# A change to a kernel

A Trainium2 kernel in Tile for eight cores. Each change is traced through the code before it is run; then its result is given, and at the end why.

## The inputs

From the reference program:

~~~python
kernel_name = 'mk_pixart_resid_d1_seqx_r4_f05788'
~~~

The reference program's inputs, by name, type and shape, before any split over the cores:

~~~text
x: bfloat16 [2, 1024, 256]
cond_1024: bfloat16 [2, 256]
ctx_1024: bfloat16 [2, 154, 256]
L0_xcond_q_mu: bfloat16 [1, 1, 256]
L0_xcond_q_logsig: bfloat16 [1, 1, 256]
L0_xcond_lnkv_g: bfloat16 [256]
L0_xcond_lnkv_b: bfloat16 [256]
L0_xcond_lnq_g: bfloat16 [256]
L0_xcond_lnq_b: bfloat16 [256]
L0_xcond_lnm_g: bfloat16 [256]
L0_xcond_lnm_b: bfloat16 [256]
L0_xcond_lnp_g: bfloat16 [256]
L0_xcond_lnp_b: bfloat16 [256]
L0_xcond_wk: bfloat16 [256, 256]
L0_xcond_bk: bfloat16 [256]
L0_xcond_wv: bfloat16 [256, 256]
L0_xcond_bv: bfloat16 [256]
L0_xcond_wq: bfloat16 [256, 256]
L0_xcond_bq: bfloat16 [256]
L0_xcond_wu: bfloat16 [256, 256]
L0_xcond_bu: bfloat16 [256]
L0_xcond_w1: bfloat16 [256, 256]
L0_xcond_b1: bfloat16 [256]
L0_xcond_w2: bfloat16 [256, 256]
L0_xcond_b2: bfloat16 [256]
L0_ffn_gate_w: bfloat16 [32, 256]
L0_ffn_gate_bias: bfloat16 [32]
L0_ffn_w_gate: bfloat16 [32, 128, 256]
L0_ffn_w_up: bfloat16 [32, 128, 256]
L0_ffn_w_down: bfloat16 [32, 256, 128]
L0_ffn_sh_gate: bfloat16 [256, 256]
L0_ffn_sh_up: bfloat16 [256, 256]
L0_ffn_sh_down: bfloat16 [256, 256]
~~~

## The kernel

This version passes the check below.

~~~python
import numpy as np
import concourse.bass as bass
from concourse import mybir
from concourse.masks import make_identity
BF = mybir.dt.bfloat16
F32 = mybir.dt.float32
FR = mybir.dt.float32r
AF = mybir.ActivationFunctionType
OP = mybir.AluOpType
AX = mybir.AxisListType
ALL = [list(range(8))]
NP = 77
LNEXP, GELU = "natural_log_exp_and_others", "gelu_and_others"
def input_shard_spec():
    e = ("core_a", "core_b", "hbm")
    return {
        "x": ("core_a", ("core_b", "hbm"), None),
        "cond_1024": ("core_a", None),
        "ctx_1024": ("core_a", None, None),
        "L0_ffn_w_gate": (e, None, None),
        "L0_ffn_w_up": (e, None, None),
        "L0_ffn_w_down": (e, None, None),
    }
def kernel(tc, ins, outs):
    nc = tc.nc
    V, A, G, T, S = nc.vector, nc.scalar, nc.gpsimd, nc.tensor, nc.sync
    out = outs[0]
    X = lambda n: ins["L0_xcond_" + n].ap()
    W = lambda n: ins["L0_ffn_" + n].ap()
    with tc.sbuf_pool(name="per", bufs=1) as P, tc.sbuf_pool(name="wk", bufs=2) as K, \
            tc.psum_pool(name="ps", bufs=2) as Q:
        every = [P.tile([128, 8, 768], BF, name=f"every{e}") for e in range(4)]
        stx = [P.tile([128, 8, 4], F32, name=f"stx{t}") for t in range(3)]
        yall = [P.tile([128, 8, 256], BF, name=f"yall{j}") for j in range(2)]
        with tc.collective(replica_groups=ALL, sems=9,
                           shared_outs=[t[:] for t in every + stx + yall]) as cc:
            ET = mybir.EngineType
            with tc.manual_schedule(engines={ET.Activation}):
                with tc.manual_schedule(engines={ET.PE, ET.DVE}):
                    r = body(tc, nc, V, A, G, T, S, ins, out, X, W, P, K, Q, every, stx, yall, cc)
                ffn(tc, nc, V, A, G, T, S, out, P, K, every, yall, cc, *r)
def body(tc, nc, V, A, G, T, S, ins, out, X, W, P, K, Q, every, stx, yall, cc):
    pid = V.partition_id()
    off = nc.s_assert_le((pid >> 2) << 2, 4)
    def bank(tag, shape, dt=F32):
        return Q.tile(shape, dt, tag=tag, name=tag)
    raw = {}
    def vec(eng, t, i, n):
        eng.dma_start(out=t[i:i + 1, :], in_=X(n).unsqueeze(0))
    def mat(eng, name, src):
        t = P.tile([128, 2, 256], BF, name="raw_" + name)
        eng.dma_start(out=t[:], in_=src.rearrange("(c p) j -> p c j", p=128))
        raw[name] = t
    def bcast(eng, name, src):
        t = P.tile([128, src.shape[-1]], BF, name="bc_" + name)
        eng.dma_start(out=t[:], in_=src.partition_broadcast(128))
        return t
    ctx = P.tile([NP, 2, 256], BF, name="ctx")
    S.dma_start(out=ctx[:], in_=ins["ctx_1024"].ap()[0].rearrange("(p j) d -> p j d", j=2))
    x = P.tile([128, 2, 256], BF, name="x")
    A.dma_start(out=x[:], in_=ins["x"].ap()[0].rearrange("(p j) d -> p j d", j=2))
    VN = [["lnkv_g", "lnkv_b"], ["bk", "bv"], ["lnm_g", "lnm_b", "b1"]]
    vecs = [P.tile([len(v), 256], BF, name=f"vecs{i}") for i, v in enumerate(VN)]
    for i, n in enumerate(VN[0]):
        vec(S, vecs[0], i, n)
    ls_b = bcast(S, "ls", X("q_logsig")[0, 0])
    mat(S, "wk", X("wk"))
    mat(S, "wq", X("wq"))
    mu_b = bcast(S, "mu", X("q_mu")[0, 0])
    for i, n in enumerate(VN[1]):
        vec(S, vecs[1], i, n)
    lq_b = bcast(S, "lq", X("lnq_g"))
    mat(S, "wv", X("wv"))
    mat(S, "wu", X("wu"))
    idf = P.tile([128, 128], F32, name="idf")
    make_identity(nc, idf[:])
    for i, n in enumerate(VN[2]):
        vec(G, vecs[2], i, n)
    rows = P.tile([1, 3, 256], BF, name="rows")
    G.dma_start(out=rows[:, 0], in_=X("bu").unsqueeze(0))
    G.dma_start(out=rows[:, 1], in_=X("b2").unsqueeze(0))
    G.dma_start(out=rows[:, 2], in_=ins["cond_1024"].ap())
    mat(S, "w1", X("w1"))
    mat(S, "w2", X("w2"))
    wnat = P.tile([128, 4, 768], BF, name="wnat")
    S.dma_start(out=wnat[:, :, 0:256], in_=W("w_gate").rearrange("e i h -> i e h"))
    S.dma_start(out=wnat[:, :, 256:512], in_=W("w_up").rearrange("e i h -> i e h"))
    for c in range(2):
        S.dma_start(
            out=wnat[:, :, 512 + c * 128:640 + c * 128],
            in_=W("w_down")[:, c * 128:(c + 1) * 128, :].rearrange("e h i -> h e i"))
    gp_b = bcast(S, "gp", X("lnp_g"))
    bp_b = bcast(S, "bp", X("lnp_b"))
    gwn = P.tile([32, 256], BF, name="gwn")
    S.dma_start(out=gwn[:], in_=W("gate_w"))
    gb_b = bcast(S, "gb", W("gate_bias"))
    mat(S, "shg", W("sh_gate"))
    mat(S, "shu", W("sh_up"))
    mat(S, "shd", W("sh_down"))
    A.preload_act_table_set(LNEXP)
    one77 = P.tile([128, 128], F32, name="one77")
    V.memset(one77[:], 1.0)
    onesr = P.tile([1, 128], FR, name="onesr")
    V.tensor_copy(out=onesr[:], in_=one77[:1])
    eps77 = P.tile([NP, 128], FR, name="eps77")
    V.tensor_scalar(out=eps77[:], in0=one77[:NP], scalar1=1e-8, scalar2=None, op0=OP.mult)
    mean_r = P.tile([128, 128], FR, name="mean_r")
    V.tensor_scalar(out=mean_r[:], in0=one77[:], scalar1=1.0 / 256, scalar2=None, op0=OP.mult)
    mhalf = P.tile([128, 1], F32, name="mhalf")
    V.memset(mhalf[:], -0.5)
    epst = P.tile([128, 1], F32, name="epst")
    V.memset(epst[:], 1e-5)
    stl = [P.tile([128, 4], F32, name=f"st{t}") for t in range(3)]
    for t in stl:
        V.memset(t[:], 0.0)
    VU = P.tile([NP, 2, 258], FR, name="VU")
    for m in range(2):
        V.tensor_copy(out=VU[:, m, 256:258], in_=one77[:NP, 0:2])
    idb = P.tile([128, 128], BF, name="idb")
    V.tensor_copy(out=idb[:], in_=idf[:])
    tie = P.tile([128, 32], F32, name="tie")
    G.iota(tie[:], pattern=[[1, 32]], base=0, channel_multiplier=0, allow_small_or_imprecise_dtypes=True)
    G.tensor_scalar(out=tie[:], in0=tie[:], scalar1=-1e-30, scalar2=None, op0=OP.mult)
    def rsq(src, np_, name, scale=1.0):
        n = src.shape[1]
        l = K.tile([128, n], F32, name=name + "l")
        r = K.tile([128, n], F32, name=name + "r")
        A.activation(out=l[:np_], in_=src, func=AF.Ln, bias=epst[:np_], scale=scale)
        A.activation(out=r[:np_], in_=l[:np_], func=AF.Exp, scale=-0.5)
        return r
    def bn(s, np_, name):
        st = K.tile([128, 6], F32, name=name + "st")
        V.bn_stats(out=st[:np_], in_=s)
        return st
    def agg(st, np_, name):
        mv = K.tile([128, 2], F32, name=name + "mv")
        V.bn_aggr(out=mv[:np_], in_=st[:np_])
        return mv
    def mstat(s, name):
        return agg(bn(s, 128, name), 128, name)
    J = range(2)
    cst = [bn(ctx[:, j], NP, f"lc{j}") for j in J]
    cmv = [agg(cst[j], NP, f"lc{j}") for j in J]
    cr_ = [rsq(cmv[j][:NP, 1:2], NP, f"lc{j}") for j in J]
    E_b = P.tile([128, 256], F32, name="E_b")
    A.activation(out=E_b[:], in_=ls_b[:], func=AF.Exp)
    xst = [bn(x[:, j], 128, f"lx{j}") for j in J]
    zc = [P.tile([NP, 256], F32, name=f"zc{j}") for j in J]
    for j in J:
        V.tensor_scalar(out=zc[j][:], in0=ctx[:, j], scalar1=cmv[j][:NP, 0:1], scalar2=cr_[j][:NP],
                        op0=OP.subtract, op1=OP.mult)
    xmv = [agg(xst[j], 128, f"lx{j}") for j in J]
    xr = [rsq(xmv[j][:, 1:2], 128, f"lx{j}") for j in J]
    wr = {}
    def conv(name):
        t = P.tile([128, 2, 256], FR, name="r_" + name)
        A.copy(out=t[:], in_=raw[name][:])
        wr[name] = t
    vcol = [P.tile([128, 2, len(v)], F32, name=f"vcol{i}") for i, v in enumerate(VN)]
    def columns(i):
        n = len(VN[i])
        vps = bank("O", [128, 2, 4], BF)
        for c in range(2):
            T.transpose(vps[:, c, 0:n], vecs[i][:, c * 128:(c + 1) * 128], idb[:n, :n])
        V.tensor_copy(out=vcol[i][:], in_=vps[:, :, 0:n])
    def col(n, c):
        i = [i for i in range(3) if n in VN[i]][0]
        k = VN[i].index(n)
        return vcol[i][:, c, k:k + 1]
    columns(0)
    N2 = 2 * NP
    xps = [bank("B", [128, 2, NP]) for c in range(2)]
    for c in range(2):
        for j in J:
            T.transpose(xps[c][:, j], zc[j][:, c * 128:(c + 1) * 128], idf[:NP, :NP])
    a0 = []
    for j in J:
        a = K.tile([128, 256], F32, name=f"a{j}")
        V.scalar_tensor_tensor(out=a[:], in0=x[:, j], scalar=xmv[j][:, 0:1], in1=E_b[:], op0=OP.subtract, op1=OP.mult)
        a0.append(a)
    conv("wk")
    xinT = P.tile([128, 2, N2], FR, name="xinT")
    V.tensor_scalar(out=xinT[:, 0], in0=xps[0][:].rearrange("p j n -> p (j n)"),
                    scalar1=col("lnkv_g", 0), scalar2=col("lnkv_b", 0), op0=OP.mult, op1=OP.add)
    A.activation(out=xinT[:, 1], in_=xps[1][:].rearrange("p j n -> p (j n)"), func=AF.Identity,
                 scale=col("lnkv_g", 1), bias=col("lnkv_b", 1))
    s = [None, None]
    for j in J:
        s[j] = K.tile([128, 256], F32, name=f"s{j}")
        V.scalar_tensor_tensor(out=s[j][:], in0=a0[j][:], scalar=xr[j][:], in1=mu_b[:], op0=OP.mult, op1=OP.add)
    wqp = bank("C", [128, 2, 256], BF)
    for c in range(2):
        for d in range(2):
            T.transpose(wqp[:, c, d * 128:(d + 1) * 128], raw["wq"][:, d, c * 128:(c + 1) * 128], idb[:])
    columns(1)
    kps = [bank("O", [128, N2]) for o in range(2)]
    for o in range(2):
        for c in range(2):
            T.matmul(kps[o][:], lhsT=wr["wk"][:, c, o * 128:(o + 1) * 128], rhs=xinT[:, c],
                     start=(c == 0), stop=(c == 1))
    wqg = P.tile([128, 2, 256], F32, name="wqg")
    wqs = P.tile([128, 2], F32, name="wqs")
    wqT = P.tile([128, 2, 256], FR, name="wqT")
    for c in range(2):
        V.tensor_tensor_reduce(out=wqg[:, c], in0=wqp[:, c], in1=lq_b[:], scale=16.0, scalar=0.0,
                               op0=OP.mult, op1=OP.add, accum_out=wqs[:, c:c + 1])
    V.tensor_scalar(out=wqs[:], in0=wqs[:], scalar1=-1.0 / 256, scalar2=None, op0=OP.mult)
    for c in range(2):
        A.activation(out=wqT[:, c], in_=wqg[:, c], func=AF.Identity, bias=wqs[:, c:c + 1], scale=1.0)
    kT = P.tile([128, 2, N2], FR, name="kT")
    A.activation(out=kT[:, 0], in_=kps[0][:], func=AF.Identity, bias=col("bk", 0), scale=1.0)
    V.tensor_scalar(out=kT[:, 1], in0=kps[1][:], scalar1=col("bk", 1), scalar2=None, op0=OP.add)
    class Stage:
        pass
    def stage_a(logits):
        g = Stage()
        g.Rb = K.tile([128, 256], F32, name="Rb")
        g.sT = [K.tile([128, 2, 128], FR, name=f"sT{j}") for j in J]
        g.mvs = [mstat(s[j][:], f"lq{j}") for j in J]
        sp = [flip(bank, T, s[j], idf) for j in J]
        rr = []
        for j in J:
            A.copy(out=g.sT[j][:], in_=sp[j][:])
            rr.append(rsq(g.mvs[j][:, 1:2], 128, f"lq{j}"))
        rp = []
        logits(g, [(0, 0), (0, 1)])
        rp.append(spread(bank, T, rr[0], idf))
        logits(g, [(1, 0)])
        rp.append(spread(bank, T, rr[1], idf))
        logits(g, [(1, 1)])
        for j in J:
            A.copy(out=g.Rb[:, j * 128:(j + 1) * 128], in_=rp[j][:])
        return g
    ga = stage_a(lambda g, l: None)
    conv("wv")
    Am = P.tile([128, 2, N2], FR, name="Am")
    aps = [bank("C", [128, N2]) for o in range(2)]
    for o in range(2):
        for c in range(2):
            T.matmul(aps[o][:], lhsT=wqT[:, c, o * 128:(o + 1) * 128], rhs=kT[:, c], start=(c == 0), stop=(c == 1))
    V.tensor_copy(out=Am[:, 0], in_=aps[0][:])
    A.copy(out=Am[:, 1], in_=aps[1][:])
    def center(dst, src, np_, name, eng):
        mv = agg(bn(src, np_, name), np_, name)
        eng.tensor_scalar(out=dst, in0=src, scalar1=mv[:np_, 0:1], scalar2=None, op0=OP.subtract)
    w1g = P.tile([128, 2, 256], FR, name="w1g")
    b1p = P.tile([128, 2], F32, name="b1p")
    wuc = P.tile([128, 2, 256], FR, name="wuc")
    w2c = P.tile([128, 2, 256], FR, name="w2c")
    crow = P.tile([1, 2, 256], FR, name="crow")
    def prep_values():
        for c in range(2):
            center(wuc[:, c], raw["wu"][:, c], 128, f"wu{c}", V)
        cr = P.tile([1, 2, 256], F32, name="cr")
        V.tensor_tensor(out=cr[:, 1], in0=rows[:, 1], in1=rows[:, 2], op=OP.add)
        center(crow[:, 0], rows[:, 0], 1, "cr0", V)
        center(crow[:, 1], cr[:, 1], 1, "cr1", V)
        vT = P.tile([128, 2, N2], FR, name="vT")
        vps = [bank("C", [128, N2]) for o in range(2)]
        for o in range(2):
            for c in range(2):
                T.matmul(vps[o][:], lhsT=wr["wv"][:, c, o * 128:(o + 1) * 128], rhs=xinT[:, c],
                         start=(c == 0), stop=(c == 1))
        for o in range(2):
            A.activation(out=vT[:, o], in_=vps[o][:], func=AF.Identity, bias=col("bv", o), scale=1.0)
        for m in range(2):
            ps = bank("O", [NP, 256])
            T.matmul(ps[:], lhsT=onesr[:, :NP], rhs=crow[:, 0], start=True, stop=False)
            for c in range(2):
                T.matmul(ps[:], lhsT=vT[:, c, m * NP:(m + 1) * NP], rhs=wuc[:, c], start=False, stop=(c == 1))
            A.copy(out=VU[:, m, 0:256], in_=ps[:])
    def prep_mlp():
        for c in range(2):
            center(w2c[:, c], raw["w2"][:, c], 128, f"w2{c}", V)
        columns(2)
        w1u = P.tile([128, 2, 256], FR, name="w1u")
        for c in range(2):
            A.activation(out=w1u[:, c], in_=raw["w1"][:, c], func=AF.Copy, scale=col("lnm_g", c))
        mp = bank("O", [128, 256])
        for c in range(2):
            T.matmul(mp[:], lhsT=mean_r[:], rhs=w1u[:, c], start=(c == 0), stop=(c == 1))
        for c in range(2):
            V.tensor_tensor(out=w1g[:, c], in0=w1u[:, c], in1=mp[:], op=OP.subtract)
        lmb = P.tile([128, 2], BF, name="lmb")
        V.tensor_copy(out=lmb[:], in_=vcol[2][:, :, 1])
        bps = bank("O", [128, 2])
        for o in range(2):
            for c in range(2):
                T.matmul(bps[:, o:o + 1], lhsT=raw["w1"][:, c, o * 128:(o + 1) * 128], rhs=lmb[:, c:c + 1],
                         start=(c == 0), stop=(c == 1))
        V.tensor_tensor(out=b1p[:], in0=bps[:], in1=vcol[2][:, :, 2], op=OP.add)
    sh = P.tile([128, 3, 2, 256], BF, name="sh")
    gwT = P.tile([128, 2, 32], BF, name="gwT")
    Bx = [P.tile([128, 256], F32, name=f"Bx{j}") for j in range(2)]
    def expert_in(e):
        tp = bank("O", [128, 768], BF)
        for b in range(6):
            T.transpose(tp[:, b * 128:(b + 1) * 128], wnat[:, e, b * 128:(b + 1) * 128], idb[:])
        return tp
    def expert_out(e, tp):
        mine = P.tile([128, 768], BF, name=f"mine{e}")
        A.copy(out=mine[:], in_=tp[:])
        cc.remote_dma_broadcast_einops(every[e][:], mine[:], remote_sem=cc.sems[e], repeat="R p f -> S p R f")
        cc.wait_inc(cc.sems[e], 16, acquire=[every[e][:]])
    def shared_in(i):
        tp = bank("O", [128, 2, 256], BF)
        for c in range(2):
            for o in range(2):
                T.transpose(tp[:, c, o * 128:(o + 1) * 128], raw[["shg", "shu", "shd"][i]][:, o, c * 128:(c + 1) * 128],
                            idb[:])
        return tp
    def shared_out(i, tp):
        A.copy(out=sh[:, i], in_=tp[:])
    def gate_in():
        gps = bank("O", [128, 2, 32], BF)
        for c in range(2):
            T.transpose(gps[:, c], gwn[:, c * 128:(c + 1) * 128], idb[:32, :32])
        return gps
    def warm(n):
        ps = bank("A", [128, 512])
        for _ in range(n):
            T.matmul(ps[:], lhsT=idb[:], rhs=raw["wk"][:].rearrange("p c j -> p (c j)"), start=True, stop=True)
    def attention():
        for t in range(3):
            nms = []
            lg = [bank("B", [NP, 256]) for m in range(2)]
            def logits(g, l):
                for j, m in l:
                    for c in range(2):
                        T.matmul(lg[m][:, j * 128:(j + 1) * 128], lhsT=Am[:, c, m * NP:(m + 1) * NP],
                                 rhs=g.sT[j][:, c], start=(c == 0), stop=(c == 1))
            if t == 0:
                g, _ = ga, logits(ga, [(0, 0), (1, 0), (0, 1), (1, 1)])
            else:
                g = stage_a(logits)
            Rb, mvs = g.Rb, g.mvs
            if t == 0:
                prep_values()
            elif t == 1:
                for j in J:
                    G.tensor_tensor(out=Bx[j][:], in0=x[:, j], in1=bp_b[:], op=OP.add)
            st = stl[t]
            e = K.tile([NP, 2, 256], FR, name="e")
            ls = K.tile([NP, 2, 256], F32, name="ls")
            nm = K.tile([NP, 2], F32, name="nm")
            for m in range(2):
                V.tensor_tensor_reduce(out=ls[:, m], in0=lg[m][:], in1=Rb[:NP], scale=1.0, scalar=-3.0e38,
                                       op0=OP.mult, op1=OP.max, accum_out=nm[:, m:m + 1])
                V.tensor_scalar(out=st[:NP, m:m + 1], in0=nm[:, m:m + 1], scalar1=-1.0, scalar2=None, op0=OP.mult)
                A.activation(out=e[:, m], in_=ls[:, m], func=AF.Exp, bias=st[:NP, m:m + 1], scale=1.0,
                             accum_out=st[:NP, 2 + m:3 + m])
            cc.remote_dma_broadcast_einops(stx[t][:], st[:], remote_sem=cc.sems[4 + t], repeat="R p f -> S p R f")
            cc.wait_inc(cc.sems[4 + t], 16, acquire=[stx[t][:]])
            up = [bank("C", [128, 258]) for j in J]
            for j in J:
                for m in range(2):
                    T.matmul(up[j][:], lhsT=eps77[:], rhs=VU[:, m], start=(m == 0), stop=False)
            if t == 0:
                prep_mlp()
            ti = [expert_in(2 * t), expert_in(2 * t + 1)] if t < 2 else [shared_in(0), shared_in(1)]
            if t:
                warm(6)
            for j in J:
                n_ = K.tile([128, 1], F32, name=f"nms{j}")
                V.tensor_scalar(out=n_[:], in0=mvs[j][:, 0:1], scalar1=-1.0, scalar2=None, op0=OP.mult)
                nms.append((n_, mvs[j]))
            if t == 2:
                shared_out(0, ti[0])
            else:
                expert_out(2 * t, ti[0])
            grp = stx[t][:NP, bass.ds(off, 4), :]
            d = K.tile([NP, 2, 4], F32, name="d")
            for c in range(2):
                V.tensor_scalar(out=d[:, c], in0=grp[:, :, c], scalar1=st[:NP, c:c + 1], scalar2=-80.0,
                                op0=OP.subtract, op1=OP.max)
            w = K.tile([NP, 2, 4], F32, name="w")
            A.activation(out=w[:], in_=d[:], func=AF.Exp, scale=-1.0)
            if t == 2:
                shared_out(1, ti[1])
                t2 = shared_in(2)
                shared_out(2, t2)
                t3 = gate_in()
                A.copy(out=gwT[:], in_=t3[:])
            else:
                expert_out(2 * t + 1, ti[1])
            ws = K.tile([NP, 2, 4], F32, name="ws")
            Ss = K.tile([NP, 2], F32, name="Ss")
            for c in range(2):
                V.scalar_tensor_tensor(out=ws[:, c], in0=w[:, c], scalar=1.0, in1=grp[:, :, 2 + c],
                                       op0=OP.mult, op1=OP.mult, accum_out=Ss[:, c:c + 1])
            V.reciprocal(out=Ss[:], in_=Ss[:])
            fVU = K.tile([NP, 2, 258], FR, name="fVU")
            for m in range(2):
                V.tensor_scalar(out=fVU[:, m], in0=VU[:, m], scalar1=Ss[:, m:m + 1], scalar2=None, op0=OP.mult)
            A.preload_act_table_set(GELU)
            for j in J:
                for m in range(2):
                    T.matmul(up[j][:], lhsT=e[:, m, j * 128:(j + 1) * 128], rhs=fVU[:, m], start=False, stop=(m == 1))
            sn, np_, gT = [], [], []
            for j in J:
                rd = K.tile([128, 1], F32, name=f"rd{j}")
                V.reciprocal(out=rd[:], in_=up[j][:, 256:257])
                q = K.tile([128, 256], F32, name=f"sn{j}")
                V.scalar_tensor_tensor(out=q[:], in0=up[j][:, 0:256], scalar=rd[:], in1=s[j][:], op0=OP.mult,
                                       op1=OP.add)
                sn.append(q)
                np_.append(flip(bank, T, q, idf))
            rms = []
            warm(2)
            for j in J:
                jk = K.tile([128, 256], F32, name=f"jk{j}")
                m2 = K.tile([128, 1], F32, name=f"m2{j}")
                A.activation(out=jk[:], in_=sn[j][:], func=AF.Square, bias=nms[j][0][:], scale=1.0, accum_out=m2[:])
                v2 = K.tile([128, 1], F32, name=f"v2{j}")
                G.tensor_scalar(out=v2[:], in0=m2[:], scalar1=1.0 / 256, scalar2=1e-5, op0=OP.mult, op1=OP.add)
                rm = K.tile([128, 1], F32, name=f"rm{j}")
                G.tensor_tensor(out=rm[:], in0=v2[:], in1=mhalf[:], op=OP.pow)
                rms.append(rm)
            op = []
            nT = K.tile([128, 2, 256], FR, name="nT")
            for j in J:
                V.tensor_copy(out=nT[:, :, j * 128:(j + 1) * 128], in_=np_[j][:])
            hp = [bank("B", [128, 256]) for o in range(2)]
            rp = bank("O", [128, 2, 128])
            Rm = K.tile([128, 256], F32, name="Rm")
            for o in range(2):
                for c in range(2):
                    T.matmul(hp[o][:], lhsT=w1g[:, c, o * 128:(o + 1) * 128], rhs=nT[:, c],
                             start=(c == 0), stop=(c == 1))
                if o == 0:
                    for j in J:
                        T.transpose(rp[:, j], rms[j][:, 0:1].to_broadcast([128, 128]), idf[:])
            warm(2)
            A.copy(out=Rm[:], in_=rp[:].rearrange("p j k -> p (j k)"))
            for o in range(2):
                hh = K.tile([128, 256], F32, name="hh")
                V.tensor_tensor(out=hh[:], in0=hp[o][:], in1=Rm[:], op=OP.mult)
                gT.append(K.tile([128, 256], FR, name=f"gT{o}"))
                A.activation(out=gT[o][:], in_=hh[:], func=AF.Gelu, bias=b1p[:, o:o + 1], scale=1.0)
            for j in J:
                op.append(bank("C", [128, 256]))
                T.matmul(op[j][:], lhsT=onesr[:], rhs=crow[:, 1], start=True, stop=False)
            A.preload_act_table_set(LNEXP)
            s3, mv3, r3, a = [], [], [], []
            for c in range(2):
                for j in J:
                    T.matmul(op[j][:], lhsT=gT[c][:, j * 128:(j + 1) * 128], rhs=w2c[:, c], start=False, stop=(c == 1))
            warm(7)
            for j in J:
                s3.append(K.tile([128, 256], F32, name=f"s3{j}"))
                V.scalar_tensor_tensor(out=s3[j][:], in0=sn[j][:], scalar=nms[j][1][:, 0:1], in1=op[j][:],
                                       op0=OP.subtract, op1=OP.add)
                a.append(K.tile([128, 256], F32, name=f"a{j}"))
                G.tensor_tensor(out=a[j][:], in0=s3[j][:], in1=gp_b[:], op=OP.mult)
            mv3.append(mstat(s3[0][:], "lp0"))
            m3 = K.tile([128, 1], F32, name="m3")
            jk = K.tile([128, 256], F32, name="jk1")
            A.activation(out=jk[:], in_=s3[1][:], func=AF.Square, accum_out=m3[:])
            r3.append(rsq(mv3[0][:, 1:2], 128, "lp0"))
            r3.append(rsq(m3[:], 128, "lp1", scale=1.0 / 256))
            for j in J:
                s[j] = K.tile([128, 256], F32, name=f"s{j}")
                V.scalar_tensor_tensor(out=s[j][:], in0=a[j][:], scalar=r3[j][:], in1=(bp_b if t < 2 else Bx[j])[:],
                                       op0=OP.mult, op1=OP.add)
    attention()
    return s, idf, idb, gb_b, tie, sh, gwT, rsq, agg, bn, bank
def ffn(tc, nc, V, A, G, T, S, out, P, K, every, yall, cc, s, idf, idb, gb_b, tie, sh, gwT, rsq, agg, bn, bank):
    J = range(2)
    x2 = s
    hTs, combs, hs = [], [], []
    for j in J:
        mv = agg(bn(x2[j][:], 128, f"lh{j}"), 128, f"lh{j}")
        r = rsq(mv[:, 1:2], 128, f"lh{j}")
        h = K.tile([128, 256], F32, name=f"z{j}")
        V.tensor_scalar(out=h[:], in0=x2[j][:], scalar1=mv[:, 0:1], scalar2=r[:], op0=OP.subtract, op1=OP.mult)
        hs.append(h)
    for j, h in enumerate(hs):
        tp = bank("A", [128, 2, 128])
        for c in range(2):
            T.transpose(tp[:, c], h[:, c * 128:(c + 1) * 128], idf[:])
        hi = P.tile([128, 2, 128], BF, name=f"hi{j}")
        lo = P.tile([128, 2, 128], BF, name=f"lo{j}")
        A.copy(out=hi[:], in_=tp[:])
        V.tensor_tensor(out=lo[:], in0=tp[:], in1=hi[:], op=OP.subtract)
        hTs.append((hi, lo))
    A.preload_act_table(AF.Silu)
    for j in J:
        rl = bank("B", [128, 32])
        for i, a in enumerate(hTs[j]):
            for c in range(2):
                T.matmul(rl[:], lhsT=a[:, c], rhs=gwT[:, c], start=(i + c == 0), stop=(i + c == 2))
        combs.append(route(K, P, V, A, rl, gb_b, tie, j))
    for j in J:
        hT, cb = hTs[j][0], combs[j]
        o = bank("O", [128, 256])
        gps = bank("A", [128, 2, 128])
        ups = bank("B", [128, 2, 128])
        for w_, ps in ((0, gps), (1, ups)):
            for q in range(2):
                for c in range(2):
                    T.matmul(ps[:, q], lhsT=sh[:, w_, c, q * 128:(q + 1) * 128], rhs=hT[:, c],
                             start=(c == 0), stop=(c == 1))
        sg = K.tile([128, 2, 128], BF, name="ssg")
        A.activation(out=sg[:], in_=gps[:], func=AF.Silu)
        ac = K.tile([128, 2, 128], BF, name="sac")
        V.tensor_tensor(out=ac[:], in0=ups[:], in1=sg[:], op=OP.mult)
        for q in range(2):
            T.matmul(o[:], lhsT=ac[:, q], rhs=sh[:, 2, q], start=(q == 0), stop=False)
        for b in range(8):
            ex = [(el, r) for el in range(4) for r in range(8)][b * 4:b * 4 + 4]
            cps = bank("C", [128, 4, 128])
            gps = bank("A", [128, 4, 128])
            ups = bank("B", [128, 4, 128])
            for k, (el, r) in enumerate(ex):
                ee = r * 4 + el
                T.matmul(cps[:, k], lhsT=cb[:, ee:ee + 1].to_broadcast([128, 128]), rhs=idb[:],
                         start=True, stop=True)
            for ps, base in ((ups, 256), (gps, 0)):
                for k, (el, r) in enumerate(ex):
                    for c in range(2):
                        T.matmul(ps[:, k], lhsT=every[el][:, r, base + c * 128:base + (c + 1) * 128],
                                 rhs=hT[:, c], start=(c == 0), stop=(c == 1))
            sg = K.tile([128, 4, 128], BF, name="sg")
            cs = K.tile([128, 4, 128], BF, name="cs")
            uc = K.tile([128, 4, 128], BF, name="uc")
            ac = K.tile([128, 4, 128], BF, name="ac")
            A.copy(out=cs[:], in_=cps[:])
            V.tensor_tensor(out=uc[:], in0=ups[:], in1=cs[:], op=OP.mult)
            A.activation(out=sg[:], in_=gps[:], func=AF.Silu)
            V.tensor_tensor(out=ac[:], in0=uc[:], in1=sg[:], op=OP.mult)
            for k, (el, r) in enumerate(ex):
                T.matmul(o[:], lhsT=ac[:, k], rhs=every[el][:, r, 512:768], start=False, stop=(b == 7 and k == 3))
        y = P.tile([128, 256], BF, name=f"y{j}")
        V.tensor_tensor(out=y[:], in0=o[:], in1=x2[j][:], op=OP.add)
        cc.remote_dma_broadcast_einops(yall[j][:], y[:], remote_sem=cc.sems[7 + j], repeat="R p f -> S p R f")
        cc.wait_inc(cc.sems[7 + j], 16, acquire=[yall[j][:]])
        S.dma_start(
            out=out[:, :, :].flatten_outer_dims().rearrange("(r p j) d -> p r j d", p=128, j=2)[:, :, j, :],
            in_=yall[j][:])
def flip(bank, T, z, idf):
    tp = bank("A", [128, 2, 128])
    for c in range(2):
        T.transpose(tp[:, c], z[:, c * 128:(c + 1) * 128], idf[:])
    return tp
def spread(bank, T, r, idf):
    rp = bank("O", [128, 128])
    T.transpose(rp[:], r[:, 0:1].to_broadcast([128, 128]), idf[:])
    return rp
def route(K, P, V, A, rl, gb_b, tie, j):
    th = K.tile([128, 32], F32, name="th")
    A.activation(out=th[:], in_=rl[:], func=AF.Tanh, scale=0.5)
    sc = K.tile([128, 32], F32, name="sc")
    V.tensor_scalar(out=sc[:], in0=th[:], scalar1=0.5, scalar2=0.5, op0=OP.mult, op1=OP.add)
    sb = K.tile([128, 8, 2, 2], F32, name="sb")
    V.tensor_tensor(out=sb[:].rearrange("p a b c -> p (a b c)"), in0=sc[:], in1=gb_b[:], op=OP.add)
    m = K.tile([128, 8, 2], F32, name="gm")
    sm = K.tile([128, 8, 2], F32, name="gsm")
    V.tensor_tensor(out=m[:], in0=sb[:, :, :, 0], in1=sb[:, :, :, 1], op=OP.max)
    V.tensor_tensor(out=sm[:], in0=sb[:, :, :, 0], in1=sb[:, :, :, 1], op=OP.add)
    g1 = K.tile([128, 8], F32, name="g1")
    g2 = K.tile([128, 8], F32, name="g2")
    V.tensor_tensor(out=g1[:], in0=m[:, :, 0], in1=m[:, :, 1], op=OP.add)
    V.tensor_tensor(out=g2[:], in0=sm[:, :, 0], in1=sm[:, :, 1], op=OP.max)
    V.tensor_tensor(out=g1[:], in0=g1[:], in1=g2[:], op=OP.max)
    t8 = K.tile([128, 8], F32, name="t8")
    V.max(out=t8[:], in_=g1[:])
    mk = K.tile([128, 8, 4], F32, name="mk")
    V.scalar_tensor_tensor(out=mk[:], in0=g1[:].unsqueeze(2).to_broadcast([128, 8, 4]), scalar=t8[:, 3:4],
                           in1=sb[:].rearrange("p a b c -> p a (b c)"), op0=OP.is_ge, op1=OP.mult)
    mf = mk[:].rearrange("p a b -> p (a b)")
    V.tensor_tensor(out=mf, in0=mf, in1=tie[:], op=OP.add)
    e8 = K.tile([128, 8], F32, name="e8")
    V.max(out=e8[:], in_=mf)
    w = K.tile([128, 32], F32, name="rw")
    sw = K.tile([128, 1], F32, name="sw")
    V.scalar_tensor_tensor(out=w[:], in0=mf, scalar=e8[:, 7:8], in1=sc[:], op0=OP.is_ge, op1=OP.mult,
                           accum_out=sw[:])
    V.tensor_scalar(out=sw[:], in0=sw[:], scalar1=1e-20, scalar2=None, op0=OP.add)
    V.reciprocal(out=sw[:], in_=sw[:])
    cb = P.tile([128, 32], BF, name=f"cb{j}")
    V.tensor_scalar(out=cb[:], in0=w[:], scalar1=sw[:], scalar2=2.5, op0=OP.mult, op1=OP.mult)
    return cb
~~~

## The check

Each version is built for the chip and then run in the instruction-level simulator with its race detector on. The run must end, and the outputs must be finite and agree with the reference within bounds. A version can fail by a data race, a semaphore race, a deadlock, NaN or inf, wrong values, a read of memory that it has not written, or a refusal by the build. The simulator fills memory that was never written with NaN and refuses most reads of bytes that still belong to an earlier tile. Tile gives a tile its slot at its first write; tiles of one tag take their slots in the order in which the code first writes them, while other ready work may be reordered; a deadlock over slots is found when the kernel is built.

## Change 1, to the kernel above

~~~diff
--- before.py
+++ after.py
@@ -76,10 +76,10 @@
     make_identity(nc, idf[:])
     for i, n in enumerate(VN[2]):
         vec(G, vecs[2], i, n)
-    rows = P.tile([1, 3, 256], BF, name="rows")
-    G.dma_start(out=rows[:, 0], in_=X("bu").unsqueeze(0))
-    G.dma_start(out=rows[:, 1], in_=X("b2").unsqueeze(0))
-    G.dma_start(out=rows[:, 2], in_=ins["cond_1024"].ap())
+    rows = P.tile([3, 256], BF, name="rows")
+    G.dma_start(out=rows[0:1], in_=X("bu").unsqueeze(0))
+    G.dma_start(out=rows[1:2], in_=X("b2").unsqueeze(0))
+    G.dma_start(out=rows[2:3], in_=ins["cond_1024"].ap())
     mat(S, "w1", X("w1"))
     mat(S, "w2", X("w2"))
     wnat = P.tile([128, 4, 768], BF, name="wnat")
@@ -100,8 +100,6 @@
     A.preload_act_table_set(LNEXP)
     one77 = P.tile([128, 128], F32, name="one77")
     V.memset(one77[:], 1.0)
-    onesr = P.tile([1, 128], FR, name="onesr")
-    V.tensor_copy(out=onesr[:], in_=one77[:1])
     eps77 = P.tile([NP, 128], FR, name="eps77")
     V.tensor_scalar(out=eps77[:], in0=one77[:NP], scalar1=1e-8, scalar2=None, op0=OP.mult)
     mean_r = P.tile([128, 128], FR, name="mean_r")
@@ -118,6 +116,9 @@
         V.tensor_copy(out=VU[:, m, 256:258], in_=one77[:NP, 0:2])
     idb = P.tile([128, 128], BF, name="idb")
     V.tensor_copy(out=idb[:], in_=idf[:])
+    sel = P.tile([3, 2], FR, name="sel")
+    V.tensor_copy(out=sel[:, 0:1], in_=idf[:3, 0:1])
+    V.tensor_tensor(out=sel[:, 1:2], in0=idf[:3, 1:2], in1=idf[:3, 2:3], op=OP.add)
     tie = P.tile([128, 32], F32, name="tie")
     G.iota(tie[:], pattern=[[1, 32]], base=0, channel_multiplier=0, allow_small_or_imprecise_dtypes=True)
     G.tensor_scalar(out=tie[:], in0=tie[:], scalar1=-1e-30, scalar2=None, op0=OP.mult)
@@ -174,25 +175,26 @@
         for j in J:
             T.transpose(xps[c][:, j], zc[j][:, c * 128:(c + 1) * 128], idf[:NP, :NP])
     a0 = []
-    for j in J:
+    def scaled(j):
         a = K.tile([128, 256], F32, name=f"a{j}")
         V.scalar_tensor_tensor(out=a[:], in0=x[:, j], scalar=xmv[j][:, 0:1], in1=E_b[:], op0=OP.subtract, op1=OP.mult)
         a0.append(a)
-    conv("wk")
+    s = [None, None]
+    def slot(j):
+        s[j] = K.tile([128, 256], F32, name=f"s{j}")
+        V.scalar_tensor_tensor(out=s[j][:], in0=a0[j][:], scalar=xr[j][:], in1=mu_b[:], op0=OP.mult, op1=OP.add)
+    scaled(0)
     xinT = P.tile([128, 2, N2], FR, name="xinT")
     V.tensor_scalar(out=xinT[:, 0], in0=xps[0][:].rearrange("p j n -> p (j n)"),
                     scalar1=col("lnkv_g", 0), scalar2=col("lnkv_b", 0), op0=OP.mult, op1=OP.add)
     A.activation(out=xinT[:, 1], in_=xps[1][:].rearrange("p j n -> p (j n)"), func=AF.Identity,
                  scale=col("lnkv_g", 1), bias=col("lnkv_b", 1))
-    s = [None, None]
-    for j in J:
-        s[j] = K.tile([128, 256], F32, name=f"s{j}")
-        V.scalar_tensor_tensor(out=s[j][:], in0=a0[j][:], scalar=xr[j][:], in1=mu_b[:], op0=OP.mult, op1=OP.add)
+    conv("wk")
+    scaled(1)
     wqp = bank("C", [128, 2, 256], BF)
     for c in range(2):
         for d in range(2):
             T.transpose(wqp[:, c, d * 128:(d + 1) * 128], raw["wq"][:, d, c * 128:(c + 1) * 128], idb[:])
-    columns(1)
     kps = [bank("O", [128, N2]) for o in range(2)]
     for o in range(2):
         for c in range(2):
@@ -205,11 +207,15 @@
         V.tensor_tensor_reduce(out=wqg[:, c], in0=wqp[:, c], in1=lq_b[:], scale=16.0, scalar=0.0,
                                op0=OP.mult, op1=OP.add, accum_out=wqs[:, c:c + 1])
     V.tensor_scalar(out=wqs[:], in0=wqs[:], scalar1=-1.0 / 256, scalar2=None, op0=OP.mult)
-    for c in range(2):
-        A.activation(out=wqT[:, c], in_=wqg[:, c], func=AF.Identity, bias=wqs[:, c:c + 1], scale=1.0)
+    slot(0)
+    conv("wv")
+    columns(1)
     kT = P.tile([128, 2, N2], FR, name="kT")
     A.activation(out=kT[:, 0], in_=kps[0][:], func=AF.Identity, bias=col("bk", 0), scale=1.0)
     V.tensor_scalar(out=kT[:, 1], in0=kps[1][:], scalar1=col("bk", 1), scalar2=None, op0=OP.add)
+    slot(1)
+    for c in range(2):
+        A.activation(out=wqT[:, c], in_=wqg[:, c], func=AF.Identity, bias=wqs[:, c:c + 1], scale=1.0)
     class Stage:
         pass
     def stage_a(logits):
@@ -221,6 +227,8 @@
         rr = []
         for j in J:
             A.copy(out=g.sT[j][:], in_=sp[j][:])
+            if j == 1:
+                logits(g, None)
             rr.append(rsq(g.mvs[j][:, 1:2], 128, f"lq{j}"))
         rp = []
         logits(g, [(0, 0), (0, 1)])
@@ -231,15 +239,20 @@
         for j in J:
             A.copy(out=g.Rb[:, j * 128:(j + 1) * 128], in_=rp[j][:])
         return g
-    ga = stage_a(lambda g, l: None)
-    conv("wv")
     Am = P.tile([128, 2, N2], FR, name="Am")
-    aps = [bank("C", [128, N2]) for o in range(2)]
-    for o in range(2):
-        for c in range(2):
-            T.matmul(aps[o][:], lhsT=wqT[:, c, o * 128:(o + 1) * 128], rhs=kT[:, c], start=(c == 0), stop=(c == 1))
-    V.tensor_copy(out=Am[:, 0], in_=aps[0][:])
-    A.copy(out=Am[:, 1], in_=aps[1][:])
+    def amat(g, l):
+        if l is not None:
+            return
+        aps = [bank("C", [128, N2]) for o in range(2)]
+        for o in range(2):
+            for c in range(2):
+                T.matmul(aps[o][:], lhsT=wqT[:, c, o * 128:(o + 1) * 128], rhs=kT[:, c], start=(c == 0), stop=(c == 1))
+        V.tensor_copy(out=Am[:, 0], in_=aps[0][:])
+        A.copy(out=Am[:, 1], in_=aps[1][:])
+    ga = stage_a(amat)
+    columns(2)
+    vT = P.tile([128, 2, N2], FR, name="vT")
+    vps = [bank("C", [128, N2]) for o in range(2)]
     def center(dst, src, np_, name, eng):
         mv = agg(bn(src, np_, name), np_, name)
         eng.tensor_scalar(out=dst, in0=src, scalar1=mv[:np_, 0:1], scalar2=None, op0=OP.subtract)
@@ -247,40 +260,36 @@
     b1p = P.tile([128, 2], F32, name="b1p")
     wuc = P.tile([128, 2, 256], FR, name="wuc")
     w2c = P.tile([128, 2, 256], FR, name="w2c")
-    crow = P.tile([1, 2, 256], FR, name="crow")
+    crow = P.tile([3, 256], FR, name="crow")
+    for c in range(2):
+        center(wuc[:, c], raw["wu"][:, c], 128, f"wu{c}", V)
+    center(crow[:], rows[:], 3, "cr", V)
+    w1u = P.tile([128, 2, 256], FR, name="w1u")
     def prep_values():
-        for c in range(2):
-            center(wuc[:, c], raw["wu"][:, c], 128, f"wu{c}", V)
-        cr = P.tile([1, 2, 256], F32, name="cr")
-        V.tensor_tensor(out=cr[:, 1], in0=rows[:, 1], in1=rows[:, 2], op=OP.add)
-        center(crow[:, 0], rows[:, 0], 1, "cr0", V)
-        center(crow[:, 1], cr[:, 1], 1, "cr1", V)
-        vT = P.tile([128, 2, N2], FR, name="vT")
-        vps = [bank("C", [128, N2]) for o in range(2)]
         for o in range(2):
             for c in range(2):
                 T.matmul(vps[o][:], lhsT=wr["wv"][:, c, o * 128:(o + 1) * 128], rhs=xinT[:, c],
                          start=(c == 0), stop=(c == 1))
         for o in range(2):
             A.activation(out=vT[:, o], in_=vps[o][:], func=AF.Identity, bias=col("bv", o), scale=1.0)
+    def prep_up():
+        pss = []
         for m in range(2):
             ps = bank("O", [NP, 256])
-            T.matmul(ps[:], lhsT=onesr[:, :NP], rhs=crow[:, 0], start=True, stop=False)
+            T.matmul(ps[:], lhsT=sel[:, 0:1].to_broadcast([3, NP]), rhs=crow[:], start=True, stop=False)
             for c in range(2):
                 T.matmul(ps[:], lhsT=vT[:, c, m * NP:(m + 1) * NP], rhs=wuc[:, c], start=False, stop=(c == 1))
-            A.copy(out=VU[:, m, 0:256], in_=ps[:])
+            pss.append(ps)
+        for m in range(2):
+            A.copy(out=VU[:, m, 0:256], in_=pss[m][:])
     def prep_mlp():
-        for c in range(2):
-            center(w2c[:, c], raw["w2"][:, c], 128, f"w2{c}", V)
-        columns(2)
-        w1u = P.tile([128, 2, 256], FR, name="w1u")
         for c in range(2):
             A.activation(out=w1u[:, c], in_=raw["w1"][:, c], func=AF.Copy, scale=col("lnm_g", c))
         mp = bank("O", [128, 256])
         for c in range(2):
             T.matmul(mp[:], lhsT=mean_r[:], rhs=w1u[:, c], start=(c == 0), stop=(c == 1))
         for c in range(2):
-            V.tensor_tensor(out=w1g[:, c], in0=w1u[:, c], in1=mp[:], op=OP.subtract)
+            center(w2c[:, c], raw["w2"][:, c], 128, f"w2{c}", G)
         lmb = P.tile([128, 2], BF, name="lmb")
         V.tensor_copy(out=lmb[:], in_=vcol[2][:, :, 1])
         bps = bank("O", [128, 2])
@@ -288,6 +297,10 @@
             for c in range(2):
                 T.matmul(bps[:, o:o + 1], lhsT=raw["w1"][:, c, o * 128:(o + 1) * 128], rhs=lmb[:, c:c + 1],
                          start=(c == 0), stop=(c == 1))
+        return mp, bps
+    def prep_mlp2(mp, bps):
+        for c in range(2):
+            V.tensor_tensor(out=w1g[:, c], in0=w1u[:, c], in1=mp[:], op=OP.subtract)
         V.tensor_tensor(out=b1p[:], in0=bps[:], in1=vcol[2][:, :, 2], op=OP.add)
     sh = P.tile([128, 3, 2, 256], BF, name="sh")
     gwT = P.tile([128, 2, 32], BF, name="gwT")
@@ -325,7 +338,7 @@
             nms = []
             lg = [bank("B", [NP, 256]) for m in range(2)]
             def logits(g, l):
-                for j, m in l:
+                for j, m in l or []:
                     for c in range(2):
                         T.matmul(lg[m][:, j * 128:(j + 1) * 128], lhsT=Am[:, c, m * NP:(m + 1) * NP],
                                  rhs=g.sT[j][:, c], start=(c == 0), stop=(c == 1))
@@ -349,6 +362,9 @@
                 V.tensor_scalar(out=st[:NP, m:m + 1], in0=nm[:, m:m + 1], scalar1=-1.0, scalar2=None, op0=OP.mult)
                 A.activation(out=e[:, m], in_=ls[:, m], func=AF.Exp, bias=st[:NP, m:m + 1], scale=1.0,
                              accum_out=st[:NP, 2 + m:3 + m])
+            if t == 0:
+                prep_up()
+                pm = prep_mlp()
             cc.remote_dma_broadcast_einops(stx[t][:], st[:], remote_sem=cc.sems[4 + t], repeat="R p f -> S p R f")
             cc.wait_inc(cc.sems[4 + t], 16, acquire=[stx[t][:]])
             up = [bank("C", [128, 258]) for j in J]
@@ -356,7 +372,7 @@
                 for m in range(2):
                     T.matmul(up[j][:], lhsT=eps77[:], rhs=VU[:, m], start=(m == 0), stop=False)
             if t == 0:
-                prep_mlp()
+                prep_mlp2(*pm)
             ti = [expert_in(2 * t), expert_in(2 * t + 1)] if t < 2 else [shared_in(0), shared_in(1)]
             if t:
                 warm(6)
@@ -439,7 +455,7 @@
                 A.activation(out=gT[o][:], in_=hh[:], func=AF.Gelu, bias=b1p[:, o:o + 1], scale=1.0)
             for j in J:
                 op.append(bank("C", [128, 256]))
-                T.matmul(op[j][:], lhsT=onesr[:], rhs=crow[:, 1], start=True, stop=False)
+                T.matmul(op[j][:], lhsT=sel[:, 1:2].to_broadcast([3, 128]), rhs=crow[:], start=True, stop=False)
             A.preload_act_table_set(LNEXP)
             s3, mv3, r3, a = [], [], [], []
             for c in range(2):
~~~

### Trace

1. The diff, hunk by hunk.
- `rows` goes from `[1, 3, 256]` to `[3, 256]`, with three one-row DMAs on the GpSimd queue.
- `onesr` is removed; `sel` `[3, 2]` FR is added, built from `idf`.
- `scaled(j)` and `slot(j)` wrap the a/s writes; `conv("wk")` moves after `xinT`; `columns(1)` (PSUM tag "O") leaves its place before `kps`.
- `slot(0)`, `conv("wv")`, `columns(1)` now stand before `kT`; `slot(1)` and `wqT` stand after it.
- `stage_a` gains `logits(g, None)` at j = 1; `amat` (tag "C") runs there.
- `columns(2)` (tag "O") moves after `stage_a`; `vT` and `vps` (tag "C") are created there.
- `crow` becomes `[3, 256]`; the centers of `wuc` and `crow` move earlier; `w1u` is allocated earlier.
- `prep_values` is split off from `prep_up` (two "O" tiles); `prep_mlp` is split into `prep_mlp` and `prep_mlp2`; the `w2c` centering goes to GpSimd.
- `logits` accepts None; `prep_up` and `prep_mlp` run before the stats broadcast.
- The `op` seed matmul uses `sel[:, 1:2]` and `crow[:]`.

2. `rows` and `sel`. Is every byte written? Rows 0, 1 and 2 come from `bu`, `b2` and `cond`, each 256 wide. `sel[:, 0:1]` copies `idf[:3, 0:1]`, giving [1, 0, 0]. `sel[:, 1:2]` adds identity columns 1 and 2, giving [0, 1, 1]. `make_identity(nc, idf[:])` comes earlier in the code. Both SBUF inputs of the add start at partition 0, so the quadrant hazard of the Trainium skill's VectorE page does not arise.

3. Do the sums still mean the same? `lhsT=sel[:, 0:1].to_broadcast([3, NP])` with `rhs=crow[:]` contracts K = 3 and yields centered `bu` on each of 77 rows. `sel[:, 1:2]` yields centered `b2` plus centered `cond`. Centering is linear, so this equals the old centering of their sum up to rounding. K agrees on both sides at 3, and both operands are FR starting at partition 0. The arithmetic holds.

4. The a/s reorder. `scaled(0)` then `scaled(1)` append to `a0` in order, so `a0[0]` exists at `slot(0)` and `a0[1]` at `slot(1)`. `s[0]` and `s[1]` are both set before `stage_a` reads `s[j][:]`. `wr["wk"]` is written by `conv("wk")` before the `kps` matmuls. No read comes before its writer here.

5. Tag "O" around `columns(1)`. The pool is `tc.psum_pool(name="ps", bufs=2)`, so each of A, B, C and O has two slots, and four tags of two fill all eight banks. First writes of "O" tiles, in code order:
- `columns(0)`: `vps`, first slot. Its only reader is `V.tensor_copy(out=vcol[0]...)`.
- `kps[0]`: second slot, first written by its c = 0 matmul.
- `kps[1]`: the first slot again, once the `vcol[0]` copy has read it. That copy must come before `xinT` in any case, since `col("lnkv_g", 0)` reads it.
- `columns(1)`: a fourth "O" tile, which needs one of those two slots back.

6. Question: is either `kps` tile read, and so released, before `columns(1)`? The lines between are the `wqg` reductions (they read `wqp`, tag "C"), the scaling of `wqs`, `slot(0)` (it reads `a0`, `xr`, `mu_b`) and `conv("wv")` (it reads `raw["wv"]`). None reads `kps`. The only readers are:
- `A.activation(out=kT[:, 0], in_=kps[0][:], func=AF.Identity, bias=col("bk", 0), scale=1.0)`
- `V.tensor_scalar(out=kT[:, 1], in0=kps[1][:], scalar1=col("bk", 1), ...)`
Both stand after `columns(1)`.

7. Could the scheduler pull those readers forward? PE, DVE and Activation are under `manual_schedule`, so code order is kept there. Even free reordering would not help, because of the data. `col("bk", c)` looks up `VN[1]`, so it returns `vcol[1][:, c, 0:1]`. `vcol[1]` is written only by `V.tensor_copy(out=vcol[i][:], in_=vps[:, :, 0:n])` inside `columns(1)`, which reads the `vps` that is waiting for a slot.

8. The cycle: the transposes into `vps` of `columns(1)` wait for `kps[0]` or `kps[1]` to be released. Release of `kps[0]` waits for `kT[:, 0]`, and release of `kps[1]` for `kT[:, 1]`. Both wait for `vcol[1]`, which waits for those same transposes. Could `columns(1)` get its slot ahead of `kps`? Tiles of one tag are first written in the order of the code, and both `kps` tiles come first. In the old text `columns(1)` stood before `kps`, so `kps[1]` waited only on the `vcol[1]` copy, which depends on no `kps`. The cycle is new and occurs on every schedule.

9. Remaining "O" uses, briefly. In `stage_a` the two `spread` tiles are read by the `Rb` copies before `columns(2)` is written. `prep_up` holds two tiles, both copied out by `A.copy(out=VU...)` before `mp` and `bps` need slots. `mp` and `bps` then hold both until `prep_mlp2`, which precedes `expert_in`, and the intervening `up` matmuls use tag "C". No second cycle shows.

10. Tag "C". `wqp` takes one slot and is read by the reductions. `aps[0]` and `aps[1]` follow; both are copied into `Am`. `vps[0]` and `vps[1]` are created early, yet first written in `prep_values`, after `Am` is read by `logits`. `up[0]` and `up[1]` come after `vT` has drained `vps`. In `stage_a` the PE has already issued the flips of both j, so `A.copy(out=Am[:, 1], in_=aps[1][:])` waits only on matmuls of `wqT` and `kT`, both earlier on ACT and DVE. This tag closes.

11. Other moved reads. `logits(g, None)` for t > 0 iterates `l or []`, that is nothing; `amat` returns unless `l` is None, so it runs once. `VU` columns 0 to 255 are written in `prep_up` before the `up` matmuls read them. `w1g` and `b1p` are written in `prep_mlp2`, before `hp` and the Gelu. `center(..., G)` on `w2c` reads only SBUF (`raw["w2"]`, `mv`), as GpSimd requires. `st` is complete before the broadcast.

12. Weighing. The operands, sums and semaphores hold; the added FR broadcast as a stationary operand is the least documented form, and the Trainium skill does not say anything against it. The certain fault is the slot cycle of step 8: two "O" slots held by `kps`, whose readers need the bias columns that a third "O" tile must produce. The forecast is a deadlock over slots, found while the kernel is built.

Verdict before the run: it deadlocks (chance of passing: 3 in 100).

### Result

The version deadlocked.

~~~text
concourse.bass_interp.DeadlockException: Deadlock detected!
Tile O_301 (needed by I-302, InstMatmult from kernel.py::165) is waiting for a slot of tag 'O' (without tag= or offset=, a tile's tag is its name) of pool 'ps' (bufs=2); all of that tag's slots are held by O_285, O_286.
If the tiles on a line above must be live at the same time, raise bufs= for their tag or give some of them another tag.
Core 0, ins I-303, InstMatmult from kernel.py::165 deadlocked waiting for instruction I-302, InstMatmult from kernel.py::165 to start in instruction I-303
Core 0, ins I-304, InstTensorCopy from kernel.py::166 deadlocked waiting for instruction I-302, InstMatmult from kernel.py::165 to complete in instruction I-304
Core 0, ins I-304, InstTensorCopy from kernel.py::166 deadlocked waiting for instruction I-303, InstMatmult from kernel.py::165 to complete in instruction I-304
Core 0, ins I-306, InstActivation from kernel.py::214 deadlocked waiting for instruction I-304, InstTensorCopy from kernel.py::166 to complete in instruction I-306
Core 0, ins I-307, InstTensorScalarPtr from kernel.py::215 deadlocked waiting for instruction I-304, InstTensorCopy from kernel.py::166 to complete in instruction I-307
Core 0, ins I-309, InstTensorScalarPtr from kernel.py::185 deadlocked waiting for instruction I-307, InstTensorScalarPtr from kernel.py::215 to start in instruction I-309
Core 0, ins I-310, InstActivation from kernel.py::218 deadlocked waiting for instruction I-306, InstActivation from kernel.py::214 to start in instruction I-310
Core 0, ins I-311, InstActivation from kernel.py::218 deadlocked waiting for instruction I-310, InstActivation from kernel.py::218 to start in instruction I-311
Core 0, ins I-317, InstBNStats from kernel.py::134 deadlocked waiting for instruction I-309, InstTensorScalarPtr from kernel.py::185 to start in instruction I-317
Core 0, ins I-319, InstBNStatsAggregate from kernel.py::138 deadlocked waiting for i
~~~

## Trying a fix

Step 8 found this: `O_301` is the `vps` of `columns(1)`, `O_285` and `O_286` are the two `kps`, and I-306 and I-307 write `kT`. The message is cut. With `columns(1)` on tag "O" and two "O" slots, `vcol[1]` must be made before `kps` takes both slots, which moving `columns(1)` supplies without another bank.

~~~diff
--- before.py
+++ after.py
@@ -196,4 +196,5 @@
         for d in range(2):
             T.transpose(wqp[:, c, d * 128:(d + 1) * 128], raw["wq"][:, d, c * 128:(c + 1) * 128], idb[:])
+    columns(1)
     kps = [bank("O", [128, N2]) for o in range(2)]
     for o in range(2):
@@ -210,5 +211,4 @@
     slot(0)
     conv("wv")
-    columns(1)
     kT = P.tile([128, 2, N2], FR, name="kT")
     A.activation(out=kT[:, 0], in_=kps[0][:], func=AF.Identity, bias=col("bk", 0), scale=1.0)
~~~

The `vcol[1]` copy reads no `kps`, so the second slot comes back and `kps[1]` can take it; both `kT` writers then find their bias. Tag O still has two slots and no tile is added. What remains is what the deadlock hid: the three-row `sel` and `crow` matmuls, the early `amat`, and `w2c` written by GpSimd. Their orders and shapes close on recounting, so a pass is likely. Chance of passing: 87 in 100.

The patched version passed the check.

The run confirms that the slot cycle is gone and that, in the simulator only and not on a chip, the rest of change 1 passes with it. The patch cures the fault and puts back only an order that the kernel before change 1 already had. It gives up the later place of `columns(1)`: its transposes again precede the `kps` matmuls on the PE. A place ahead of the `wqp` transposes would serve too. No hunk was tested alone.

## Why change 1 failed

The deciding rule is that a slot returns only after its tile's last use (for both `kps` here, a read), while tiles of one tag are first written in code order. The check's text states the order, and the message shows the held slots.

Before the change, `columns(1)` took its slot ahead of `kps`, so `kps[1]` waited only for the `vcol[1]` copy.

On a chip. The build stops while the instructions are being ordered, so no program exists and nothing reaches a chip.

The trace in hindsight. Step 8 decided it, supported by the slot order of step 5 and the reader list of step 6. These three hold, and the message agrees with them.

The patched version keeps `sel`, the three-row `crow`, the other uses of "O" and the moved "C" tiles. Its pass settles in the simulator, for the version as a whole, the points weighed in steps 2, 3, 9, 10 and 11, and the FR broadcast as `lhsT` that step 12 called the least documented form. The trace named no second fault, and the run showed none.

To carry over. When a change moves a tile past others of its tag, list the tag's first writes in code order. Check that the slot each tile needs is freed by a last use that does not depend, through data such as a bias column or through an engine's kept order, on the tile that waits for the slot.
